# A change to a kernel

A Trainium2 kernel in Tile for eight cores. Each change is traced through the code before it is run; then its result is given, and at the end why.

## The inputs

From the reference program:

~~~python
kernel_name = 'mk_sandwich_d1_jaxref_r4_6f7050'
~~~

The reference program's inputs, by name, type and shape, before any split over the cores:

~~~text
L0_attn_x: bfloat16 [2, 2048, 256]
L0_attn_w_qkv: bfloat16 [256, 768]
L0_attn_w_proj: bfloat16 [256, 256]
L0_attn_q_gamma: bfloat16 [16]
L0_attn_q_beta: bfloat16 [16]
L0_attn_k_gamma: bfloat16 [16]
L0_attn_k_beta: bfloat16 [16]
L0_ffn_router_w: bfloat16 [8, 256]
L0_ffn_experts_bias: bfloat16 [8]
L0_ffn_w1: bfloat16 [8, 256, 512]
L0_ffn_w3: bfloat16 [8, 256, 512]
L0_ffn_w2: bfloat16 [8, 512, 256]
L0_ffn_sw1: bfloat16 [1, 256, 512]
L0_ffn_sw3: bfloat16 [1, 256, 512]
L0_ffn_sw2: bfloat16 [1, 512, 256]
~~~

## The kernel

This version passes the check below.

~~~python
import concourse.bass as bass
import concourse.tile as tile
from concourse import mybir
from concourse.masks import make_identity
F32 = mybir.dt.float32
BF = mybir.dt.bfloat16
U32 = mybir.dt.uint32
ALU = mybir.AluOpType
ACTF = mybir.ActivationFunctionType
AX = mybir.AxisListType
EPS = 1e-5
P = 128
NB = 4
NT = 16
H = 16
D = 16
C = 256
E = 9
HID = 512
def input_shard_spec():
    return {"L0_attn_x": ("core_a", None, None)}
def kernel(tc, ins, outs):
    nc = tc.nc
    out = outs[0]
    x = ins["L0_attn_x"]
    V, S, G, PE, SY = nc.vector, nc.scalar, nc.gpsimd, nc.tensor, nc.sync
    from contextlib import ExitStack
    with ExitStack() as ctx:
        const = ctx.enter_context(tc.sbuf_pool(name="const", bufs=1))
        work = ctx.enter_context(tc.sbuf_pool(name="work", bufs=2))
        small = ctx.enter_context(tc.sbuf_pool(name="small", bufs=4))
        ptp = ctx.enter_context(tc.sbuf_pool(name="ptp", bufs=4))
        pss = ctx.enter_context(tc.psum_pool(name="pss", bufs=2))
        psa = ctx.enter_context(tc.psum_pool(name="psa", bufs=1))
        psm = ctx.enter_context(tc.psum_pool(name="psm", bufs=3))
        pid = SY.partition_id()
        wqkv = const.tile([P, 2, 768], BF, name="wqkv")
        S.dma_start(out=wqkv[:], in_=ins["L0_attn_w_qkv"][:, :].rearrange("(c p) n -> p c n", p=P))
        xt = []
        for j in range(4):
            t = const.tile([P, 4, C], BF, name=f"x{j}")
            off = ((pid + j) % 4) * 512
            SY.dma_start(out=t[:], in_=x[0, bass.ds(off, 512), :].rearrange("(p n) d -> p n d", n=4))
            xt.append(t)
        gq = const.tile([P, D], BF, name="gq")
        bq = const.tile([P, D], BF, name="bq")
        gk = const.tile([P, D], BF, name="gk")
        S.dma_start(out=gq[:], in_=ins["L0_attn_q_gamma"][:].partition_broadcast(P))
        S.dma_start(out=bq[:], in_=ins["L0_attn_q_beta"][:].partition_broadcast(P))
        S.dma_start(out=gk[:], in_=ins["L0_attn_k_gamma"][:].partition_broadcast(P))
        ebias = const.tile([P, 8], BF, name="ebias")
        S.dma_start(out=ebias[:], in_=ins["L0_ffn_experts_bias"][:].partition_broadcast(P))
        rw = const.tile([8, C], BF, name="rw")
        S.dma_start(out=rw[:], in_=ins["L0_ffn_router_w"][:, :])
        wp = const.tile([P, 2, C], BF, name="wp")
        S.dma_start(out=wp[:], in_=ins["L0_attn_w_proj"][:, :].rearrange("(c p) n -> p c n", p=P))
        ident = const.tile([P, P], BF, name="ident")
        make_identity(nc, ident[:])
        cen = const.tile([P, 2, P], BF, name="cen")
        V.memset(cen[:], -1.0 / C)
        V.tensor_tensor(cen[:, 0, :], cen[:, 0, :], ident[:], ALU.add)
        nhalf = const.tile([P, 1], F32, name="nhalf")
        G.memset(nhalf[:], -0.5)
        iota8 = const.tile([P, 8], F32, name="iota8")
        G.iota(iota8[:], [[1, 8]], base=0, channel_multiplier=0, allow_small_or_imprecise_dtypes=True)
        tiny = const.tile([P, 1], F32, name="tiny")
        G.memset(tiny[:], 1e-12)
        KT = const.tile([P, 4, 2048], BF, name="KT")
        QT = const.tile([P, 4, 512], BF, name="QT")
        VA = const.tile([P, NT, H, D + 1], BF, name="VA")
        G.memset(VA[:, :, :, D], 1.0)
        kaug = [const.tile([P, H, 32], BF, name=f"kaug{i}") for i in range(2)]
        qaug = [const.tile([P, H, 32], BF, name=f"qaug{i}") for i in range(2)]
        for i in range(2):
            V.memset(kaug[i][:].bitcast(U32), 0)
            V.memset(kaug[i][:, :, D], 1.0)
            V.memset(qaug[i][:].bitcast(U32), 0)
        wc = const.tile([P, 2, 768], BF, name="wc")
        for co in range(2):
            for (lo, n) in ((0, 512), (512, 256)):
                pw = psm.tile([P, 512], F32, name="m")
                for ci in range(2):
                    PE.matmul(pw[:, :n], lhsT=cen[:, 0 if ci == co else 1, :], rhs=wqkv[:, ci, lo:lo + n],
                              start=ci == 0, stop=ci == 1)
                if lo == 0:
                    mw = small.tile([P, 32], F32, name="mw")
                    V.tensor_reduce(mw[:], pw[:].rearrange("p (h d) -> p h d", d=D), AX.X, ALU.add)
                    mw2 = small.tile([P, 32], F32, name="mw2")
                    V.tensor_scalar(mw2[:], mw[:], 1.0 / D, None, ALU.mult)
                    V.tensor_tensor(wc[:, co, :512].rearrange("p (h d) -> p h d", d=D),
                                    pw[:].rearrange("p (h d) -> p h d", d=D),
                                    mw2[:].unsqueeze(2).broadcast_to([P, 32, D]), ALU.subtract)
                else:
                    S.copy(wc[:, co, 512:], pw[:, :256])
        qa = const.tile([P, D], F32, name="qa")
        qb = const.tile([P, D], F32, name="qb")
        V.scalar_tensor_tensor(qa[:], gq[:], 0.25, gk[:], ALU.mult, ALU.mult)
        V.scalar_tensor_tensor(qb[:], bq[:], 0.25, gk[:], ALU.mult, ALU.mult)
        rwT = const.tile([P, 2, 8], BF, name="rwT")
        prw = psm.tile([P, 2, 8], BF, name="m")
        for c in range(2):
            PE.transpose(prw[:, c, :], rw[:, c * P:(c + 1) * P], ident[:8, :8])
        V.tensor_copy(rwT[:], prw[:])
        def rstd_act(dst, src):
            l = small.tile(list(src.shape), F32, name="lnv")
            S.activation(l[:], src, ACTF.Ln)
            S.activation(dst, l[:], ACTF.Exp, scale=-0.5)
        def keys(tb):
            j, n = tb // 4, tb % 4
            xs = xt[j][:, n, :]
            st = small.tile([P, 6], F32, name="st")
            V.bn_stats(st[:], xs)
            mv = small.tile([P, 2], F32, name="mv")
            V.bn_aggr(mv[:], st[:])
            ex = small.tile([P, 1], F32, name="ex")
            V.tensor_scalar(ex[:], mv[:, 1:2], EPS, EPS, ALU.add, ALU.mult)
            px = psm.tile([P, 2, P], BF, name="m")
            for c in range(2):
                PE.transpose(px[:, c, :], xs[:, c * P:(c + 1) * P], ident[:])
            xT = work.tile([P, 2, P], BF, name="xT")
            V.tensor_copy(xT[:], px[:])
            pk = psm.tile([P, 512], F32, name="m")
            for c in range(2):
                PE.matmul(pk[:], lhsT=xT[:, c, :], rhs=wc[:, c, 256:768], start=c == 0, stop=c == 1)
            sq = work.tile([P, C], F32, name="sq")
            S.activation(sq[:], pk[:, :C], ACTF.Square)
            own = tb < NB
            vr = small.tile([P, H + 1], F32, name="vr")
            ss = small.tile([P, H], F32, name="ss")
            V.tensor_reduce(ss[:], sq[:].rearrange("p (h d) -> p h d", d=D), AX.X, ALU.add)
            V.tensor_scalar(vr[:, :H], ss[:], 1.0 / D, ex[:], ALU.mult, ALU.add)
            V.tensor_scalar(vr[:, H:], mv[:, 1:2], EPS, None, ALU.add)
            rs = small.tile([P, H + 1], F32, name="rs")
            rstd_act(rs[:], vr[:])
            ka = kaug[tb % 2]
            V.tensor_tensor(ka[:, :, :D], pk[:, :C].rearrange("p (h d) -> p h d", d=D),
                            rs[:, :H].unsqueeze(2).broadcast_to([P, H, D]), ALU.mult)
            V.tensor_scalar(VA[:, tb, :, :D], pk[:, C:].rearrange("p (h d) -> p h d", d=D), rs[:, H:], None, ALU.mult)
            pt = psm.tile([P, 4, P], BF, name="m")
            for g in range(4):
                PE.transpose(pt[:, g, :], ka[:, 4 * g:4 * g + 4, :].rearrange("p h d -> p (h d)"), ident[:])
            V.tensor_copy(KT[:, :, tb * P:(tb + 1) * P], pt[:])
            if own:
                pq = psm.tile([P, 512], F32, name="m")
                for c in range(2):
                    PE.matmul(pq[:, :C], lhsT=xT[:, c, :], rhs=wc[:, c, :256], start=c == 0, stop=c == 1)
                sq = work.tile([P, C], F32, name="sq")
                S.activation(sq[:], pq[:, :C], ACTF.Square)
                ss = small.tile([P, H], F32, name="ss")
                V.tensor_reduce(ss[:], sq[:].rearrange("p (h d) -> p h d", d=D), AX.X, ALU.add)
                vq = small.tile([P, H], F32, name="vq")
                V.tensor_scalar(vq[:], ss[:], 1.0 / D, ex[:], ALU.mult, ALU.add)
                rq = small.tile([P, H], F32, name="rq")
                rstd_act(rq[:], vq[:])
                q1 = work.tile([P, H, D], F32, name="q1")
                V.tensor_tensor(q1[:], pq[:, :C].rearrange("p (h d) -> p h d", d=D),
                                rq[:].unsqueeze(2).broadcast_to([P, H, D]), ALU.mult)
                G.tensor_tensor(q1[:], q1[:], qa[:].unsqueeze(1).broadcast_to([P, H, D]), ALU.mult)
                G.tensor_tensor(q1[:], q1[:], qb[:].unsqueeze(1).broadcast_to([P, H, D]), ALU.add)
                qt = qaug[tb % 2]
                V.tensor_copy(qt[:, :, :D], q1[:])
                q2 = work.tile([P, H, D], F32, name="q2")
                S.activation(q2[:], q1[:], ACTF.Square)
                n2 = small.tile([P, H], F32, name="n2")
                V.tensor_reduce(n2[:], q2[:], AX.X, ALU.add)
                ln2 = small.tile([P, H], F32, name="ln2")
                S.activation(ln2[:], n2[:], ACTF.Ln, scale=16.0, bias=tiny[:])
                mb = small.tile([P, H], F32, name="mb")
                S.activation(mb[:], ln2[:], ACTF.Exp, scale=0.5)
                V.tensor_scalar(qt[:, :, D], mb[:], -1.0, None, ALU.mult)
                pt = psm.tile([P, 4, P], BF, name="m")
                for g in range(4):
                    PE.transpose(pt[:, g, :], qt[:, 4 * g:4 * g + 4, :].rearrange("p h d -> p (h d)"), ident[:])
                V.tensor_copy(QT[:, :, tb * P:(tb + 1) * P], pt[:])
        w1 = const.tile([P, E, 2, HID], BF, name="w1")
        w3 = const.tile([P, E, 2, HID], BF, name="w3")
        w2 = const.tile([P, E, 4, C], BF, name="w2")
        def load_expert(e):
            if e == 8:
                a, b, c = ins["L0_ffn_sw1"][0, :, :], ins["L0_ffn_sw3"][0, :, :], ins["L0_ffn_sw2"][0, :, :]
            else:
                a, b, c = ins["L0_ffn_w1"][e, :, :], ins["L0_ffn_w3"][e, :, :], ins["L0_ffn_w2"][e, :, :]
            SY.dma_start(out=w1[:, e], in_=a.rearrange("(c p) h -> p c h", p=P))
            SY.dma_start(out=w3[:, e], in_=b.rearrange("(c p) h -> p c h", p=P))
            SY.dma_start(out=w2[:, e], in_=c.rearrange("(k p) d -> p k d", p=P))
        def attn_tb(n, tb, av):
            for p in range(2):
                s = pss.tile([P, 1024], F32, name="s")
                for g in range(4):
                    for b in range(2):
                        r = 2 * p + b
                        PE.matmul(s[:, b * 512 + g * P:b * 512 + (g + 1) * P],
                                  lhsT=KT[32 * r:32 * r + 32, g, tb * P:(tb + 1) * P],
                                  rhs=QT[32 * r:32 * r + 32, g, n * P:(n + 1) * P], start=True, stop=True)
                pt = ptp.tile([P, 1024], BF, name="pt")
                S.activation(pt[:], s[:], ACTF.Exp)
                for b in range(2):
                    for g in range(4):
                        h = 4 * g + 2 * p + b
                        PE.matmul(av[:, h, :], lhsT=pt[:, b * 512 + g * P:b * 512 + (g + 1) * P],
                                  rhs=VA[:, tb, h, :], start=(tb == 0 and p == 0 and b == 0 and g == 0),
                                  stop=(tb == NT - 1), skip_group_check=True)
        def rstd_pool(dst, var):
            ve = small.tile([P, 1], F32, name="ve")
            G.tensor_scalar(ve[:], var, EPS, None, ALU.add)
            G.tensor_tensor(dst, ve[:], nhalf[:], ALU.pow)
        def ln_stats(src):
            st = small.tile([P, 6], F32, name="lst")
            V.bn_stats(st[:], src)
            mv = small.tile([P, 2], F32, name="lmv")
            V.bn_aggr(mv[:], st[:])
            rs = small.tile([P, 1], F32, name="lrs")
            rstd_pool(rs[:], mv[:, 1:2])
            return mv, rs
        def moe(n, av):
            rec = small.tile([P, H], F32, name="rec")
            V.reciprocal(rec[:], av[:, :, D])
            o = work.tile([P, H, D], BF, name="o")
            V.tensor_tensor(o[:], av[:, :, :D], rec[:].unsqueeze(2).broadcast_to([P, H, D]), ALU.mult)
            po = psm.tile([P, 2, P], BF, name="m")
            for c in range(2):
                PE.transpose(po[:, c, :], o[:, 8 * c:8 * c + 8, :].rearrange("p h d -> p (h d)"), ident[:])
            oT = work.tile([P, 2, P], BF, name="oT")
            V.tensor_copy(oT[:], po[:])
            pp = psm.tile([P, 512], F32, name="m")
            for c in range(2):
                PE.matmul(pp[:, :C], lhsT=oT[:, c, :], rhs=wp[:, c, :], start=c == 0, stop=c == 1)
            mv, rs = ln_stats(pp[:, :C])
            t = work.tile([P, C], F32, name="t")
            V.tensor_scalar(t[:], pp[:, :C], mv[:, 0:1], rs[:], ALU.subtract, ALU.mult)
            x1 = work.tile([P, C], F32, name="x1")
            V.tensor_tensor(x1[:], t[:], xt[0][:, n, :], ALU.add)
            mv, rs = ln_stats(x1[:])
            xn = work.tile([P, C], F32, name="xn")
            V.tensor_scalar(xn[:], x1[:], mv[:, 0:1], rs[:], ALU.subtract, ALU.mult)
            xh = work.tile([P, 2, C], BF, name="xh")
            V.tensor_copy(xh[:, 0, :], xn[:])
            V.tensor_tensor(xh[:, 1, :], xn[:], xh[:, 0, :], ALU.subtract)
            px = psm.tile([P, 4, P], BF, name="m")
            for i in range(2):
                for c in range(2):
                    PE.transpose(px[:, 2 * i + c, :], xh[:, i, c * P:(c + 1) * P], ident[:])
            xT = work.tile([P, 4, P], BF, name="x2T")
            V.tensor_copy(xT[:], px[:])
            yield
            pl = psm.tile([P, 512], F32, name="m")
            for i in range(4):
                PE.matmul(pl[:, :8], lhsT=xT[:, i, :], rhs=rwT[:, i % 2, :], start=i == 0, stop=i == 3)
            lg = small.tile([P, 8], F32, name="lg")
            V.tensor_tensor(lg[:], pl[:, :8], ebias[:], ALU.add)
            mx = small.tile([P, 8], F32, name="mx")
            V.max(mx[:], lg[:])
            ix = small.tile([P, 8], U32, name="ix")
            V.max_index(ix[:], mx[:], lg[:])
            ixf = small.tile([P, 2], F32, name="ixf")
            V.tensor_copy(ixf[:], ix[:, 0:2])
            dl = small.tile([P, 1], F32, name="dl")
            V.tensor_tensor(dl[:], mx[:, 0:1], mx[:, 1:2], ALU.subtract)
            th0 = small.tile([P, 1], F32, name="th0")
            S.activation(th0[:], dl[:], ACTF.Tanh, scale=0.5)
            wa = small.tile([P, 1], F32, name="wa")
            V.tensor_scalar(wa[:], th0[:], 1.0, 0.25, ALU.add, ALU.mult)
            wb = small.tile([P, 1], F32, name="wb")
            V.tensor_scalar(wb[:], wa[:], -1.0, 0.5, ALU.mult, ALU.add)
            cw1 = small.tile([P, 8], F32, name="cw1")
            V.tensor_scalar(cw1[:], iota8[:], ixf[:, 0:1], wa[:], ALU.is_equal, ALU.mult)
            cw2 = small.tile([P, 8], F32, name="cw2")
            V.tensor_scalar(cw2[:], iota8[:], ixf[:, 1:2], wb[:], ALU.is_equal, ALU.mult)
            cw = small.tile([P, 8], F32, name="cw")
            V.tensor_tensor(cw[:], cw1[:], cw2[:], ALU.add)
            yield
            acc = work.tile([P, C], F32, name="acc")
            for ei, e in enumerate([8] + list(range(8))):
                h = work.tile([P, 4, P], BF, name="h")
                for half in range(2):
                    gu = psm.tile([P, 2, 2, P], F32, name="m")
                    for wi, w in enumerate((w1, w3)):
                        for k in range(2):
                            hb = 2 * half + k
                            for c in range(2):
                                PE.matmul(gu[:, wi, k, :], lhsT=w[:, e, c, hb * P:(hb + 1) * P], rhs=xT[:, c, :],
                                          start=c == 0, stop=c == 1)
                    th = work.tile([P, 2, P], F32, name="th")
                    S.activation(th[:], gu[:, 0], ACTF.Tanh, scale=0.5)
                    sg = work.tile([P, 2, P], F32, name="sg")
                    V.scalar_tensor_tensor(sg[:], th[:], 1.0, gu[:, 0], ALU.add, ALU.mult)
                    V.tensor_tensor(h[:, 2 * half:2 * half + 2, :], sg[:], gu[:, 1], ALU.mult)
                    yield
                py = psm.tile([P, 512], F32, name="m")
                for k in range(4):
                    PE.matmul(py[:, :C], lhsT=h[:, k, :], rhs=w2[:, e, k, :], start=k == 0, stop=k == 3)
                if ei == 0:
                    V.tensor_scalar(acc[:], py[:, :C], 0.5, None, ALU.mult)
                else:
                    V.scalar_tensor_tensor(acc[:], py[:, :C], cw[:, e:e + 1], acc[:], ALU.mult, ALU.add)
            mv, rs = ln_stats(acc[:])
            t = work.tile([P, C], F32, name="t")
            V.tensor_scalar(t[:], acc[:], mv[:, 0:1], rs[:], ALU.subtract, ALU.mult)
            mine = work.tile([P, C], BF, name="mine")
            V.tensor_tensor(mine[:], t[:], x1[:], ALU.add)
            every = work.tile([P, 8, C], BF, name="every", bufs=4)
            with tc.collective(replica_groups=[list(range(8))], shared_outs=[every[:]], sems=1) as cc:
                (recv,) = cc.sems
                cc.remote_dma_broadcast_einops(every[:], mine[:], remote_sem=recv, repeat="R p f -> S p R f")
                cc.wait_inc(recv, 16, acquire=[every[:]])
            SY.dma_start(out=out[:, :, :].flatten().rearrange("(r p n d) -> n p r d", r=8, p=P, n=4)[n], in_=every[:])
        prev = None
        for n in range(NB):
            av = psa.tile([P, H, D + 1], F32, name="av")
            for tb in range(NT):
                if n == 0:
                    if tb == 0:
                        keys(0)
                    if tb + 1 < NT:
                        keys(tb + 1)
                    if tb >= 4 and tb - 4 < E:
                        load_expert([8, 0, 1, 2, 3, 4, 5, 6, 7][tb - 4])
                attn_tb(n, tb, av)
                if prev is not None:
                    for _ in range(2 if tb < 6 else 1):
                        next(prev, None)
            if prev is not None:
                for _ in prev:
                    pass
            prev = moe(n, av)
        for _ in prev:
            pass
~~~

## The check

Each version is built for the chip and then run in the instruction-level simulator with its race detector on. The run must end, and the outputs must be finite and agree with the reference within bounds. A version can fail by a data race, a semaphore race, a deadlock, NaN or inf, wrong values, a read of memory that it has not written, or a refusal by the build. The simulator fills memory that was never written with NaN and refuses most reads of bytes that still belong to an earlier tile. Tile gives a tile its slot at its first write; tiles of one tag take their slots in the order in which the code first writes them, while other ready work may be reordered; a deadlock over slots is found when the kernel is built.

## Change 1, to the kernel above

~~~diff
--- before.py
+++ after.py
@@ -2,12 +2,16 @@
 import concourse.tile as tile
 from concourse import mybir
 from concourse.masks import make_identity
+from contextlib import ExitStack
 F32 = mybir.dt.float32
 BF = mybir.dt.bfloat16
+HF = mybir.dt.float16
 U32 = mybir.dt.uint32
+I32 = mybir.dt.int32
 ALU = mybir.AluOpType
 ACTF = mybir.ActivationFunctionType
 AX = mybir.AxisListType
+ET = mybir.EngineType
 EPS = 1e-5
 P = 128
 NB = 4
@@ -17,6 +21,7 @@
 C = 256
 E = 9
 HID = 512
+RSQRT_MAGIC = float(0x5F3759DF)
 def input_shard_spec():
     return {"L0_attn_x": ("core_a", None, None)}
 def kernel(tc, ins, outs):
@@ -24,7 +29,6 @@
     out = outs[0]
     x = ins["L0_attn_x"]
     V, S, G, PE, SY = nc.vector, nc.scalar, nc.gpsimd, nc.tensor, nc.sync
-    from contextlib import ExitStack
     with ExitStack() as ctx:
         const = ctx.enter_context(tc.sbuf_pool(name="const", bufs=1))
         work = ctx.enter_context(tc.sbuf_pool(name="work", bufs=2))
@@ -32,7 +36,8 @@
         ptp = ctx.enter_context(tc.sbuf_pool(name="ptp", bufs=4))
         pss = ctx.enter_context(tc.psum_pool(name="pss", bufs=2))
         psa = ctx.enter_context(tc.psum_pool(name="psa", bufs=1))
-        psm = ctx.enter_context(tc.psum_pool(name="psm", bufs=3))
+        psg = ctx.enter_context(tc.psum_pool(name="psg", bufs=2))
+        psy = ctx.enter_context(tc.psum_pool(name="psy", bufs=1))
         pid = SY.partition_id()
         wqkv = const.tile([P, 2, 768], BF, name="wqkv")
         S.dma_start(out=wqkv[:], in_=ins["L0_attn_w_qkv"][:, :].rearrange("(c p) n -> p c n", p=P))
@@ -48,133 +53,156 @@
         S.dma_start(out=gq[:], in_=ins["L0_attn_q_gamma"][:].partition_broadcast(P))
         S.dma_start(out=bq[:], in_=ins["L0_attn_q_beta"][:].partition_broadcast(P))
         S.dma_start(out=gk[:], in_=ins["L0_attn_k_gamma"][:].partition_broadcast(P))
-        ebias = const.tile([P, 8], BF, name="ebias")
-        S.dma_start(out=ebias[:], in_=ins["L0_ffn_experts_bias"][:].partition_broadcast(P))
-        rw = const.tile([8, C], BF, name="rw")
-        S.dma_start(out=rw[:], in_=ins["L0_ffn_router_w"][:, :])
-        wp = const.tile([P, 2, C], BF, name="wp")
-        S.dma_start(out=wp[:], in_=ins["L0_attn_w_proj"][:, :].rearrange("(c p) n -> p c n", p=P))
         ident = const.tile([P, P], BF, name="ident")
         make_identity(nc, ident[:])
+        identh = const.tile([P, P], HF, name="identh")
+        V.tensor_copy(identh[:], ident[:])
         cen = const.tile([P, 2, P], BF, name="cen")
         V.memset(cen[:], -1.0 / C)
         V.tensor_tensor(cen[:, 0, :], cen[:, 0, :], ident[:], ALU.add)
+        KT = const.tile([P, 4, 2048], HF, name="KT")
+        QT = const.tile([P, 4, 512], HF, name="QT")
+        VA = const.tile([P, NT, H, D + 1], HF, name="VA")
+        kaug = [const.tile([P, H, 32], HF, name=f"kaug{i}") for i in range(2)]
+        qaug = const.tile([P, H, 32], HF, name="qaug")
+        for t in kaug + [qaug]:
+            G.memset(t[:].bitcast(U32), 0)
+        for i in range(2):
+            G.memset(kaug[i][:, :, D], 1.0)
+        G.memset(VA[:, :, :, D], 1.0)
         nhalf = const.tile([P, 1], F32, name="nhalf")
         G.memset(nhalf[:], -0.5)
         iota8 = const.tile([P, 8], F32, name="iota8")
         G.iota(iota8[:], [[1, 8]], base=0, channel_multiplier=0, allow_small_or_imprecise_dtypes=True)
-        tiny = const.tile([P, 1], F32, name="tiny")
-        G.memset(tiny[:], 1e-12)
-        KT = const.tile([P, 4, 2048], BF, name="KT")
-        QT = const.tile([P, 4, 512], BF, name="QT")
-        VA = const.tile([P, NT, H, D + 1], BF, name="VA")
-        G.memset(VA[:, :, :, D], 1.0)
-        kaug = [const.tile([P, H, 32], BF, name=f"kaug{i}") for i in range(2)]
-        qaug = [const.tile([P, H, 32], BF, name=f"qaug{i}") for i in range(2)]
-        for i in range(2):
-            V.memset(kaug[i][:].bitcast(U32), 0)
-            V.memset(kaug[i][:, :, D], 1.0)
-            V.memset(qaug[i][:].bitcast(U32), 0)
-        wc = const.tile([P, 2, 768], BF, name="wc")
+        wc = const.tile([P, 2, 768], HF, name="wc")
         for co in range(2):
             for (lo, n) in ((0, 512), (512, 256)):
-                pw = psm.tile([P, 512], F32, name="m")
+                pw = psg.tile([P, 512], F32, name="gu") if lo == 0 else psy.tile([P, 512], F32, name="y")
                 for ci in range(2):
                     PE.matmul(pw[:, :n], lhsT=cen[:, 0 if ci == co else 1, :], rhs=wqkv[:, ci, lo:lo + n],
                               start=ci == 0, stop=ci == 1)
                 if lo == 0:
+                    pwh = pw[:].rearrange("p (h d) -> p h d", d=D)
                     mw = small.tile([P, 32], F32, name="mw")
-                    V.tensor_reduce(mw[:], pw[:].rearrange("p (h d) -> p h d", d=D), AX.X, ALU.add)
-                    mw2 = small.tile([P, 32], F32, name="mw2")
-                    V.tensor_scalar(mw2[:], mw[:], 1.0 / D, None, ALU.mult)
-                    V.tensor_tensor(wc[:, co, :512].rearrange("p (h d) -> p h d", d=D),
-                                    pw[:].rearrange("p (h d) -> p h d", d=D),
-                                    mw2[:].unsqueeze(2).broadcast_to([P, 32, D]), ALU.subtract)
+                    V.tensor_reduce(mw[:], pwh, AX.X, ALU.add)
+                    V.scalar_tensor_tensor(wc[:, co, :512].rearrange("p (h d) -> p h d", d=D),
+                                           mw[:].unsqueeze(2).broadcast_to([P, 32, D]), -1.0 / D, pwh,
+                                           ALU.mult, ALU.add)
                 else:
                     S.copy(wc[:, co, 512:], pw[:, :256])
         qa = const.tile([P, D], F32, name="qa")
         qb = const.tile([P, D], F32, name="qb")
         V.scalar_tensor_tensor(qa[:], gq[:], 0.25, gk[:], ALU.mult, ALU.mult)
         V.scalar_tensor_tensor(qb[:], bq[:], 0.25, gk[:], ALU.mult, ALU.mult)
-        rwT = const.tile([P, 2, 8], BF, name="rwT")
-        prw = psm.tile([P, 2, 8], BF, name="m")
-        for c in range(2):
-            PE.transpose(prw[:, c, :], rw[:, c * P:(c + 1) * P], ident[:8, :8])
-        V.tensor_copy(rwT[:], prw[:])
-        def rstd_act(dst, src):
-            l = small.tile(list(src.shape), F32, name="lnv")
-            S.activation(l[:], src, ACTF.Ln)
-            S.activation(dst, l[:], ACTF.Exp, scale=-0.5)
-        def keys(tb):
-            j, n = tb // 4, tb % 4
-            xs = xt[j][:, n, :]
-            st = small.tile([P, 6], F32, name="st")
-            V.bn_stats(st[:], xs)
-            mv = small.tile([P, 2], F32, name="mv")
-            V.bn_aggr(mv[:], st[:])
-            ex = small.tile([P, 1], F32, name="ex")
-            V.tensor_scalar(ex[:], mv[:, 1:2], EPS, EPS, ALU.add, ALU.mult)
-            px = psm.tile([P, 2, P], BF, name="m")
+        am = small.tile([P, 1], F32, name="am")
+        V.tensor_reduce(am[:], qa[:], AX.X, ALU.max, apply_absolute_value=True)
+        bm = small.tile([P, 1], F32, name="bm")
+        V.tensor_reduce(bm[:], qb[:], AX.X, ALU.add, apply_absolute_value=True)
+        negm = const.tile([P, 1], F32, name="negm")
+        V.tensor_scalar(am[:], am[:], 4.0, bm[:], ALU.mult, ALU.add)
+        V.tensor_scalar(negm[:], am[:], -4.0, None, ALU.mult)
+        V.tensor_copy(qaug[:, :, D], negm[:].broadcast_to([P, H]))
+        def rsqrt(dst, v, shape):
+            y = small.tile(shape, F32, name="ry")
+            V.tensor_scalar(y[:].bitcast(I32), v.bitcast(I32), -0.5, RSQRT_MAGIC, ALU.mult, ALU.add)
+            for it in range(3):
+                a = small.tile(shape, F32, name="ra")
+                V.scalar_tensor_tensor(a[:], y[:], -0.5, y[:], ALU.mult, ALU.mult)
+                V.tensor_tensor(a[:], a[:], v, ALU.mult)
+                y2 = small.tile(shape, F32, name="ry")
+                V.scalar_tensor_tensor(dst if it == 2 else y2[:], a[:], 1.5, y[:], ALU.add, ALU.mult)
+                y = y2
+        mvs = const.tile([P, NT, 2], F32, name="mvs")
+        exs = const.tile([P, NT], F32, name="exs")
+        def stats(j):
+            for n in range(4):
+                st = small.tile([P, 6], F32, name="st")
+                V.bn_stats(st[:], xt[j][:, n, :])
+                V.bn_aggr(mvs[:, 4 * j + n, :], st[:])
+            V.tensor_scalar(exs[:, 4 * j:4 * j + 4], mvs[:, 4 * j:4 * j + 4, 1], EPS, EPS, ALU.add, ALU.mult)
+        xTs = {}
+        def xpose(pr):
+            px = psy.tile([P, 2, 2, P], BF, name="y")
+            for i in range(2):
+                tb = 2 * pr + i
+                for c in range(2):
+                    PE.transpose(px[:, c, i, :], xt[tb // 4][:, tb % 4, c * P:(c + 1) * P], ident[:])
+            xT = work.tile([P, 2, 2, P], BF, name="xT")
+            V.tensor_copy(xT[:], px[:])
+            xTs[pr] = xT
+        def kpair(pr):
+            xpose(pr)
+            xT = xTs[pr]
+            yield
+            pk = []
+            sq = work.tile([P, 2, C], F32, name="sq")
+            for i in range(2):
+                t = psg.tile([P, 512], F32, name="gu")
+                for c in range(2):
+                    PE.matmul(t[:], lhsT=xT[:, c, i, :], rhs=wc[:, c, 256:768], start=c == 0, stop=c == 1)
+                S.activation(sq[:, i, :], t[:, :C], ACTF.Square)
+                pk.append(t)
+            vr = small.tile([P, 2, H + 1], F32, name="vr")
+            ss = small.tile([P, 2, H], F32, name="ss")
+            V.tensor_reduce(ss[:], sq[:].rearrange("p i (h d) -> p i h d", d=D), AX.X, ALU.add)
+            V.scalar_tensor_tensor(vr[:, :, :H], ss[:], 1.0 / D,
+                                   exs[:, 2 * pr:2 * pr + 2].unsqueeze(2).broadcast_to([P, 2, H]), ALU.mult, ALU.add)
+            V.tensor_scalar(vr[:, :, H], mvs[:, 2 * pr:2 * pr + 2, 1], EPS, None, ALU.add)
+            rs = small.tile([P, 2, H + 1], F32, name="rs")
+            rsqrt(rs[:], vr[:], [P, 2, H + 1])
+            yield
+            for i in range(2):
+                tb = 2 * pr + i
+                V.tensor_tensor(kaug[i][:, :, :D], pk[i][:, :C].rearrange("p (h d) -> p h d", d=D),
+                                rs[:, i, :H].unsqueeze(2).broadcast_to([P, H, D]), ALU.mult)
+                V.tensor_scalar(VA[:, tb, :, :D], pk[i][:, C:].rearrange("p (h d) -> p h d", d=D),
+                                rs[:, i, H:], None, ALU.mult)
+            yield
+            pt = psy.tile([P, 4, 2, P], HF, name="y")
+            for i in range(2):
+                for g in range(4):
+                    PE.transpose(pt[:, g, i, :], kaug[i][:, 4 * g:4 * g + 4, :].rearrange("p h d -> p (h d)"), identh[:])
+            V.tensor_copy(KT[:, :, pr * 256:(pr + 1) * 256].rearrange("p g (i t) -> p g i t", i=2), pt[:])
+            yield
+        def qblock(n, xT, i):
+            pq = psg.tile([P, 512], F32, name="gu")
             for c in range(2):
-                PE.transpose(px[:, c, :], xs[:, c * P:(c + 1) * P], ident[:])
-            xT = work.tile([P, 2, P], BF, name="xT")
-            V.tensor_copy(xT[:], px[:])
-            pk = psm.tile([P, 512], F32, name="m")
-            for c in range(2):
-                PE.matmul(pk[:], lhsT=xT[:, c, :], rhs=wc[:, c, 256:768], start=c == 0, stop=c == 1)
-            sq = work.tile([P, C], F32, name="sq")
-            S.activation(sq[:], pk[:, :C], ACTF.Square)
-            own = tb < NB
-            vr = small.tile([P, H + 1], F32, name="vr")
-            ss = small.tile([P, H], F32, name="ss")
+                PE.matmul(pq[:, :C], lhsT=xT[:, c, i, :], rhs=wc[:, c, :256], start=c == 0, stop=c == 1)
+            sq = work.tile([P, C], F32, name="sqq")
+            S.activation(sq[:], pq[:, :C], ACTF.Square)
+            ss = small.tile([P, H], F32, name="ssq")
             V.tensor_reduce(ss[:], sq[:].rearrange("p (h d) -> p h d", d=D), AX.X, ALU.add)
-            V.tensor_scalar(vr[:, :H], ss[:], 1.0 / D, ex[:], ALU.mult, ALU.add)
-            V.tensor_scalar(vr[:, H:], mv[:, 1:2], EPS, None, ALU.add)
-            rs = small.tile([P, H + 1], F32, name="rs")
-            rstd_act(rs[:], vr[:])
-            ka = kaug[tb % 2]
-            V.tensor_tensor(ka[:, :, :D], pk[:, :C].rearrange("p (h d) -> p h d", d=D),
-                            rs[:, :H].unsqueeze(2).broadcast_to([P, H, D]), ALU.mult)
-            V.tensor_scalar(VA[:, tb, :, :D], pk[:, C:].rearrange("p (h d) -> p h d", d=D), rs[:, H:], None, ALU.mult)
-            pt = psm.tile([P, 4, P], BF, name="m")
+            vq = small.tile([P, H], F32, name="vq")
+            V.tensor_scalar(vq[:], ss[:], 1.0 / D, exs[:, n:n + 1], ALU.mult, ALU.add)
+            rq = small.tile([P, H], F32, name="rq")
+            rsqrt(rq[:], vq[:], [P, H])
+            q1 = work.tile([P, H, D], F32, name="q1")
+            V.tensor_tensor(q1[:], pq[:, :C].rearrange("p (h d) -> p h d", d=D),
+                            rq[:].unsqueeze(2).broadcast_to([P, H, D]), ALU.mult)
+            yield
+            V.tensor_tensor(q1[:], q1[:], qa[:].unsqueeze(1).broadcast_to([P, H, D]), ALU.mult)
+            V.tensor_tensor(qaug[:, :, :D], q1[:], qb[:].unsqueeze(1).broadcast_to([P, H, D]), ALU.add)
+            pt = psy.tile([P, 4, P], HF, name="y")
             for g in range(4):
-                PE.transpose(pt[:, g, :], ka[:, 4 * g:4 * g + 4, :].rearrange("p h d -> p (h d)"), ident[:])
-            V.tensor_copy(KT[:, :, tb * P:(tb + 1) * P], pt[:])
-            if own:
-                pq = psm.tile([P, 512], F32, name="m")
-                for c in range(2):
-                    PE.matmul(pq[:, :C], lhsT=xT[:, c, :], rhs=wc[:, c, :256], start=c == 0, stop=c == 1)
-                sq = work.tile([P, C], F32, name="sq")
-                S.activation(sq[:], pq[:, :C], ACTF.Square)
-                ss = small.tile([P, H], F32, name="ss")
-                V.tensor_reduce(ss[:], sq[:].rearrange("p (h d) -> p h d", d=D), AX.X, ALU.add)
-                vq = small.tile([P, H], F32, name="vq")
-                V.tensor_scalar(vq[:], ss[:], 1.0 / D, ex[:], ALU.mult, ALU.add)
-                rq = small.tile([P, H], F32, name="rq")
-                rstd_act(rq[:], vq[:])
-                q1 = work.tile([P, H, D], F32, name="q1")
-                V.tensor_tensor(q1[:], pq[:, :C].rearrange("p (h d) -> p h d", d=D),
-                                rq[:].unsqueeze(2).broadcast_to([P, H, D]), ALU.mult)
-                G.tensor_tensor(q1[:], q1[:], qa[:].unsqueeze(1).broadcast_to([P, H, D]), ALU.mult)
-                G.tensor_tensor(q1[:], q1[:], qb[:].unsqueeze(1).broadcast_to([P, H, D]), ALU.add)
-                qt = qaug[tb % 2]
-                V.tensor_copy(qt[:, :, :D], q1[:])
-                q2 = work.tile([P, H, D], F32, name="q2")
-                S.activation(q2[:], q1[:], ACTF.Square)
-                n2 = small.tile([P, H], F32, name="n2")
-                V.tensor_reduce(n2[:], q2[:], AX.X, ALU.add)
-                ln2 = small.tile([P, H], F32, name="ln2")
-                S.activation(ln2[:], n2[:], ACTF.Ln, scale=16.0, bias=tiny[:])
-                mb = small.tile([P, H], F32, name="mb")
-                S.activation(mb[:], ln2[:], ACTF.Exp, scale=0.5)
-                V.tensor_scalar(qt[:, :, D], mb[:], -1.0, None, ALU.mult)
-                pt = psm.tile([P, 4, P], BF, name="m")
-                for g in range(4):
-                    PE.transpose(pt[:, g, :], qt[:, 4 * g:4 * g + 4, :].rearrange("p h d -> p (h d)"), ident[:])
-                V.tensor_copy(QT[:, :, tb * P:(tb + 1) * P], pt[:])
+                PE.transpose(pt[:, g, :], qaug[:, 4 * g:4 * g + 4, :].rearrange("p h d -> p (h d)"), identh[:])
+            V.tensor_copy(QT[:, :, n * P:(n + 1) * P], pt[:])
+            yield
+        ebias = const.tile([P, 8], BF, name="ebias")
+        rw = const.tile([8, C], BF, name="rw")
+        rwT = const.tile([P, 2, 8], HF, name="rwT")
+        wp = const.tile([P, 2, C], BF, name="wp")
         w1 = const.tile([P, E, 2, HID], BF, name="w1")
         w3 = const.tile([P, E, 2, HID], BF, name="w3")
         w2 = const.tile([P, E, 4, C], BF, name="w2")
+        def load_misc():
+            SY.dma_start(out=wp[:], in_=ins["L0_attn_w_proj"][:, :].rearrange("(c p) n -> p c n", p=P))
+            SY.dma_start(out=ebias[:], in_=ins["L0_ffn_experts_bias"][:].partition_broadcast(P))
+            SY.dma_start(out=rw[:], in_=ins["L0_ffn_router_w"][:, :])
+        def router_w():
+            prw = psy.tile([P, 2, 8], BF, name="y")
+            for c in range(2):
+                PE.transpose(prw[:, c, :], rw[:, c * P:(c + 1) * P], ident[:8, :8])
+            V.tensor_copy(rwT[:], prw[:])
         def load_expert(e):
             if e == 8:
                 a, b, c = ins["L0_ffn_sw1"][0, :, :], ins["L0_ffn_sw3"][0, :, :], ins["L0_ffn_sw2"][0, :, :]
@@ -183,46 +211,52 @@
             SY.dma_start(out=w1[:, e], in_=a.rearrange("(c p) h -> p c h", p=P))
             SY.dma_start(out=w3[:, e], in_=b.rearrange("(c p) h -> p c h", p=P))
             SY.dma_start(out=w2[:, e], in_=c.rearrange("(k p) d -> p k d", p=P))
-        def attn_tb(n, tb, av):
-            for p in range(2):
-                s = pss.tile([P, 1024], F32, name="s")
+        avs = {}
+        def qk(i):
+            n, tb, p = i // 32, (i // 2) % 16, i % 2
+            s = pss.tile([P, 1024], F32, name="s")
+            for g in range(4):
+                for b in range(2):
+                    r = 2 * p + b
+                    PE.matmul(s[:, b * 512 + g * P:b * 512 + (g + 1) * P],
+                              lhsT=KT[32 * r:32 * r + 32, g, tb * P:(tb + 1) * P],
+                              rhs=QT[32 * r:32 * r + 32, g, n * P:(n + 1) * P], start=True, stop=True)
+            return s
+        def av(i, pt):
+            n, tb, p = i // 32, (i // 2) % 16, i % 2
+            if i % 32 == 0:
+                avs[n] = psa.tile([P, H, D + 1], F32, name="av")
+            a = avs[n]
+            for b in range(2):
                 for g in range(4):
-                    for b in range(2):
-                        r = 2 * p + b
-                        PE.matmul(s[:, b * 512 + g * P:b * 512 + (g + 1) * P],
-                                  lhsT=KT[32 * r:32 * r + 32, g, tb * P:(tb + 1) * P],
-                                  rhs=QT[32 * r:32 * r + 32, g, n * P:(n + 1) * P], start=True, stop=True)
-                pt = ptp.tile([P, 1024], BF, name="pt")
-                S.activation(pt[:], s[:], ACTF.Exp)
-                for b in range(2):
-                    for g in range(4):
-                        h = 4 * g + 2 * p + b
-                        PE.matmul(av[:, h, :], lhsT=pt[:, b * 512 + g * P:b * 512 + (g + 1) * P],
-                                  rhs=VA[:, tb, h, :], start=(tb == 0 and p == 0 and b == 0 and g == 0),
-                                  stop=(tb == NT - 1), skip_group_check=True)
-        def rstd_pool(dst, var):
-            ve = small.tile([P, 1], F32, name="ve")
-            G.tensor_scalar(ve[:], var, EPS, None, ALU.add)
-            G.tensor_tensor(dst, ve[:], nhalf[:], ALU.pow)
+                    h = 4 * g + 2 * p + b
+                    PE.matmul(a[:, h, :], lhsT=pt[:, b * 512 + g * P:b * 512 + (g + 1) * P],
+                              rhs=VA[:, tb, h, :], start=(i % 32 == 0 and b == 0 and g == 0),
+                              stop=(tb == NT - 1), skip_group_check=True)
         def ln_stats(src):
             st = small.tile([P, 6], F32, name="lst")
             V.bn_stats(st[:], src)
             mv = small.tile([P, 2], F32, name="lmv")
             V.bn_aggr(mv[:], st[:])
+            ve = small.tile([P, 1], F32, name="ve")
+            G.tensor_scalar(ve[:], mv[:, 1:2], EPS, None, ALU.add)
             rs = small.tile([P, 1], F32, name="lrs")
-            rstd_pool(rs[:], mv[:, 1:2])
+            G.tensor_tensor(rs[:], ve[:], nhalf[:], ALU.pow)
             return mv, rs
-        def moe(n, av):
+        def moe(n):
+            a = avs[n]
             rec = small.tile([P, H], F32, name="rec")
-            V.reciprocal(rec[:], av[:, :, D])
-            o = work.tile([P, H, D], BF, name="o")
-            V.tensor_tensor(o[:], av[:, :, :D], rec[:].unsqueeze(2).broadcast_to([P, H, D]), ALU.mult)
-            po = psm.tile([P, 2, P], BF, name="m")
+            V.reciprocal(rec[:], a[:, :, D])
+            o = work.tile([P, H, D], HF, name="o")
+            V.tensor_tensor(o[:], a[:, :, :D], rec[:].unsqueeze(2).broadcast_to([P, H, D]), ALU.mult)
+            yield
+            po = psy.tile([P, 2, P], HF, name="y")
             for c in range(2):
-                PE.transpose(po[:, c, :], o[:, 8 * c:8 * c + 8, :].rearrange("p h d -> p (h d)"), ident[:])
-            oT = work.tile([P, 2, P], BF, name="oT")
+                PE.transpose(po[:, c, :], o[:, 8 * c:8 * c + 8, :].rearrange("p h d -> p (h d)"), identh[:])
+            oT = work.tile([P, 2, P], HF, name="oT")
             V.tensor_copy(oT[:], po[:])
-            pp = psm.tile([P, 512], F32, name="m")
+            yield
+            pp = psy.tile([P, 512], F32, name="y")
             for c in range(2):
                 PE.matmul(pp[:, :C], lhsT=oT[:, c, :], rhs=wp[:, c, :], start=c == 0, stop=c == 1)
             mv, rs = ln_stats(pp[:, :C])
@@ -230,22 +264,21 @@
             V.tensor_scalar(t[:], pp[:, :C], mv[:, 0:1], rs[:], ALU.subtract, ALU.mult)
             x1 = work.tile([P, C], F32, name="x1")
             V.tensor_tensor(x1[:], t[:], xt[0][:, n, :], ALU.add)
+            yield
+            yield
             mv, rs = ln_stats(x1[:])
-            xn = work.tile([P, C], F32, name="xn")
+            xn = work.tile([P, C], HF, name="xn")
             V.tensor_scalar(xn[:], x1[:], mv[:, 0:1], rs[:], ALU.subtract, ALU.mult)
-            xh = work.tile([P, 2, C], BF, name="xh")
-            V.tensor_copy(xh[:, 0, :], xn[:])
-            V.tensor_tensor(xh[:, 1, :], xn[:], xh[:, 0, :], ALU.subtract)
-            px = psm.tile([P, 4, P], BF, name="m")
+            yield
+            px = psy.tile([P, 2, P], HF, name="y")
+            for c in range(2):
+                PE.transpose(px[:, c, :], xn[:, c * P:(c + 1) * P], identh[:])
+            xT = work.tile([P, 2, P], HF, name="x2T")
+            V.tensor_copy(xT[:], px[:])
+            yield
+            pl = psy.tile([P, 512], F32, name="y")
             for i in range(2):
-                for c in range(2):
-                    PE.transpose(px[:, 2 * i + c, :], xh[:, i, c * P:(c + 1) * P], ident[:])
-            xT = work.tile([P, 4, P], BF, name="x2T")
-            V.tensor_copy(xT[:], px[:])
-            yield
-            pl = psm.tile([P, 512], F32, name="m")
-            for i in range(4):
-                PE.matmul(pl[:, :8], lhsT=xT[:, i, :], rhs=rwT[:, i % 2, :], start=i == 0, stop=i == 3)
+                PE.matmul(pl[:, :8], lhsT=xT[:, i, :], rhs=rwT[:, i, :], start=i == 0, stop=i == 1)
             lg = small.tile([P, 8], F32, name="lg")
             V.tensor_tensor(lg[:], pl[:, :8], ebias[:], ALU.add)
             mx = small.tile([P, 8], F32, name="mx")
@@ -256,43 +289,56 @@
             V.tensor_copy(ixf[:], ix[:, 0:2])
             dl = small.tile([P, 1], F32, name="dl")
             V.tensor_tensor(dl[:], mx[:, 0:1], mx[:, 1:2], ALU.subtract)
-            th0 = small.tile([P, 1], F32, name="th0")
-            S.activation(th0[:], dl[:], ACTF.Tanh, scale=0.5)
-            wa = small.tile([P, 1], F32, name="wa")
-            V.tensor_scalar(wa[:], th0[:], 1.0, 0.25, ALU.add, ALU.mult)
-            wb = small.tile([P, 1], F32, name="wb")
-            V.tensor_scalar(wb[:], wa[:], -1.0, 0.5, ALU.mult, ALU.add)
-            cw1 = small.tile([P, 8], F32, name="cw1")
-            V.tensor_scalar(cw1[:], iota8[:], ixf[:, 0:1], wa[:], ALU.is_equal, ALU.mult)
-            cw2 = small.tile([P, 8], F32, name="cw2")
-            V.tensor_scalar(cw2[:], iota8[:], ixf[:, 1:2], wb[:], ALU.is_equal, ALU.mult)
-            cw = small.tile([P, 8], F32, name="cw")
-            V.tensor_tensor(cw[:], cw1[:], cw2[:], ALU.add)
-            yield
+            wts = {}
+            def weights():
+                th0 = small.tile([P, 1], F32, name="th0")
+                S.activation(th0[:], dl[:], ACTF.Tanh, scale=0.5)
+                wa = small.tile([P, 1], F32, name="wa")
+                V.tensor_scalar(wa[:], th0[:], 1.0, 0.25, ALU.add, ALU.mult)
+                wb = small.tile([P, 1], F32, name="wb")
+                V.tensor_scalar(wb[:], wa[:], -1.0, 0.5, ALU.mult, ALU.add)
+                cw1 = small.tile([P, 8], F32, name="cw1")
+                V.tensor_scalar(cw1[:], iota8[:], ixf[:, 0:1], wa[:], ALU.is_equal, ALU.mult)
+                cw2 = small.tile([P, 8], F32, name="cw2")
+                V.tensor_scalar(cw2[:], iota8[:], ixf[:, 1:2], wb[:], ALU.is_equal, ALU.mult)
+                cw = small.tile([P, 8], F32, name="cw")
+                V.tensor_tensor(cw[:], cw1[:], cw2[:], ALU.add)
+                wts["cw"] = cw
             acc = work.tile([P, C], F32, name="acc")
-            for ei, e in enumerate([8] + list(range(8))):
+            def down(ei, e, h):
+                py = psy.tile([P, 512], F32, name="y")
+                for k in range(4):
+                    PE.matmul(py[:, :C], lhsT=h[:, k, :], rhs=w2[:, e, k, :], start=k == 0, stop=k == 3)
+                if ei == 0:
+                    V.tensor_scalar(acc[:], py[:, :C], 0.5, None, ALU.mult)
+                else:
+                    V.scalar_tensor_tensor(acc[:], py[:, :C], wts["cw"][:, e:e + 1], acc[:], ALU.mult, ALU.add)
+            order = [8] + list(range(8))
+            pend = None
+            for ei, e in enumerate(order):
                 h = work.tile([P, 4, P], BF, name="h")
                 for half in range(2):
-                    gu = psm.tile([P, 2, 2, P], F32, name="m")
+                    gu = psg.tile([P, 2, 2, P], F32, name="gu")
                     for wi, w in enumerate((w1, w3)):
                         for k in range(2):
                             hb = 2 * half + k
                             for c in range(2):
                                 PE.matmul(gu[:, wi, k, :], lhsT=w[:, e, c, hb * P:(hb + 1) * P], rhs=xT[:, c, :],
                                           start=c == 0, stop=c == 1)
+                    if half == 1 and pend is not None:
+                        down(*pend)
+                        pend = None
                     th = work.tile([P, 2, P], F32, name="th")
                     S.activation(th[:], gu[:, 0], ACTF.Tanh, scale=0.5)
+                    if ei == 0 and half == 0:
+                        weights()
                     sg = work.tile([P, 2, P], F32, name="sg")
                     V.scalar_tensor_tensor(sg[:], th[:], 1.0, gu[:, 0], ALU.add, ALU.mult)
                     V.tensor_tensor(h[:, 2 * half:2 * half + 2, :], sg[:], gu[:, 1], ALU.mult)
                     yield
-                py = psm.tile([P, 512], F32, name="m")
-                for k in range(4):
-                    PE.matmul(py[:, :C], lhsT=h[:, k, :], rhs=w2[:, e, k, :], start=k == 0, stop=k == 3)
-                if ei == 0:
-                    V.tensor_scalar(acc[:], py[:, :C], 0.5, None, ALU.mult)
-                else:
-                    V.scalar_tensor_tensor(acc[:], py[:, :C], cw[:, e:e + 1], acc[:], ALU.mult, ALU.add)
+                pend = (ei, e, h)
+            yield
+            down(*pend)
             mv, rs = ln_stats(acc[:])
             t = work.tile([P, C], F32, name="t")
             V.tensor_scalar(t[:], acc[:], mv[:, 0:1], rs[:], ALU.subtract, ALU.mult)
@@ -304,24 +350,64 @@
                 cc.remote_dma_broadcast_einops(every[:], mine[:], remote_sem=recv, repeat="R p f -> S p R f")
                 cc.wait_inc(recv, 16, acquire=[every[:]])
             SY.dma_start(out=out[:, :, :].flatten().rearrange("(r p n d) -> n p r d", r=8, p=P, n=4)[n], in_=every[:])
-        prev = None
-        for n in range(NB):
-            av = psa.tile([P, H, D + 1], F32, name="av")
-            for tb in range(NT):
-                if n == 0:
-                    if tb == 0:
-                        keys(0)
-                    if tb + 1 < NT:
-                        keys(tb + 1)
-                    if tb >= 4 and tb - 4 < E:
-                        load_expert([8, 0, 1, 2, 3, 4, 5, 6, 7][tb - 4])
-                attn_tb(n, tb, av)
-                if prev is not None:
-                    for _ in range(2 if tb < 6 else 1):
-                        next(prev, None)
-            if prev is not None:
-                for _ in prev:
-                    pass
-            prev = moe(n, av)
-        for _ in prev:
-            pass
+        def drain(gen):
+            for _ in gen:
+                pass
+        stats(0)
+        k0 = kpair(0)
+        next(k0)
+        q0 = qblock(0, xTs[0], 0)
+        next(k0)
+        next(q0)
+        drain(q0)
+        drain(k0)
+        load_misc()
+        def phase0_side():
+            for pr in range(1, 8):
+                if pr % 2 == 0:
+                    stats(pr // 2)
+                g = kpair(pr)
+                next(g)
+                if pr == 1:
+                    keep = [xTs[0], xTs[1]]
+                yield
+                for _ in g:
+                    yield
+                if pr == 1:
+                    yield from qblock(1, xTs[0], 1)
+                load_expert([8, 0, 1, 2, 3, 4, 5][pr - 1])
+            router_w()
+            load_expert(6)
+            load_expert(7)
+            yield
+        total = NB * 32
+        with tc.manual_schedule(engines={ET.PE, ET.Activation}):
+            side = phase0_side()
+            extra = []
+            s_next = qk(0)
+            pts = {}
+            for i in range(total):
+                s_cur = s_next
+                if i + 1 < total:
+                    s_next = qk(i + 1)
+                pt = ptp.tile([P, 1024], BF, name="pt")
+                S.activation(pt[:], s_cur[:], ACTF.Exp)
+                pts[i] = pt
+                next(side, None)
+                if i - 1 in pts:
+                    av(i - 1, pts.pop(i - 1))
+                if i % 32 == 31 and i + 1 < total:
+                    av(i, pts.pop(i))
+                    drain(side)
+                    n = i // 32
+                    side = moe(n)
+                    if n + 2 < NB:
+                        def chain(m, q):
+                            yield from m
+                            yield from q
+                        xpose(1) if n == 0 else None
+                        side = chain(qblock(n + 2, xTs[1], n), side)
+            if total - 1 in pts:
+                av(total - 1, pts.pop(total - 1))
+            drain(side)
+            drain(moe(NB - 1))
~~~

### Trace

1. The diff in order.
 - Imports and constants: `HF`, `I32`, `ET`, `RSQRT_MAGIC`.
 - PSUM pools: `psm` (3) becomes `psg` (2, tag `gu`) and `psy` (1, tag `y`).
 - Constants: `KT`, `QT`, `VA`, `kaug`, `wc` become fp16. There is one `qaug`, plus `identh`. The memsets move to GpSimd.
 - Weight fold: `mw` is used directly in one `scalar_tensor_tensor`.
 - Softmax bound: `negm` replaces the per-row bound.
 - `rsqrt`: integer seed and three Newton trips, tags `ry` and `ra`.
 - `stats`, `xpose`, `kpair`, `qblock` replace `keys`, two token blocks at a time.
 - `load_misc` and `router_w` are new, and `rwT` is fp16.
 - `qk` and `av` replace `attn_tb`, with index `i` split into `n, tb, p`.
 - `moe`: `o`, `oT`, `xn`, `xT` become fp16, `down` is delayed, and more yields are added.
 - Driver: prologue, `phase0_side`, then 128 steps under `manual_schedule` for PE and Activation.

2. PSUM space. `pss` has 2 tiles of 4096 B, which is 4 banks. `av` is 16*17*4 = 1088 B, 1 bank. `psg` takes 2 and `psy` takes 1. The sum is 8, the number the Trainium skill gives in its PSUM page. The largest `y` tile is `[P, 4, 2, P]` fp16 = 2048 B, exactly one bank. It fits.

3. Prologue slots. `next(k0)` twice writes two `gu` tiles, `pk[0]` and `pk[1]`. Then `next(q0)` wants a third for `pq`. Can `pk[0]` be released? Its last readers are the `kaug` and `VA` writes of the third stage of `kpair`, later in the code. They need `pk` and `rs`, neither of which comes from `pq`. This part is outside the manual schedule, so that ready vector work may go first. No cycle. `pt` of `qblock` then takes the `y` slot ahead of `pt` of `kpair`, and `V.tensor_copy(QT...)` frees it.

4. `rsqrt`. `V.tensor_scalar(y[:].bitcast(I32), v.bitcast(I32), -0.5, RSQRT_MAGIC, ...)` computes in fp32, so a seed loses low integer bits. The three Newton trips absorb that. `a = -0.5*y*y`, `a *= v`, `(a+1.5)*y` is the right step. On the third trip `y2` is never written, so it takes no slot. Values close.

5. Bound. With k normalised to length at most 4, the score is at most 4*(4*max|qa| + sum|qb|), and `negm` is its negative. The fp16 rounding of `negm` is the same for every key of a row and cancels in the division. Closed, barring extreme gammas.

6. `av` bank reuse. `avs[1]` is first written by `av(32)`, at trip 33. `chain(qblock(2,...), moe(0))` reaches `V.reciprocal(rec[:], a[:, :, D])` only at trip 34. Does the PE wait on itself? Those vector reads depend on `av(31)` alone. VectorE is not in `{ET.PE, ET.Activation}`, so they can be taken earlier. No cycle.

7. `QT`. Block 1 is written in `qblock(1, ...)` during side calls 5 and 6, trips 4 and 5. `qk(32)` is issued at trip 31. Block 2 is written at trip 33 and read by `qk(64)` at trip 63. Block 3 follows the same pattern. All are written before use. `xTs[1]` is rebuilt by `xpose(1)` before it is passed on, so its old slot is not read.

8. `KT` against `qk`, by hand. The prologue writes pair 0, columns 0 to 255. Question: is pair 1 (columns 256 to 511) written before `qk(4)`, for which `tb = (4 // 2) % 16 = 2`? In a trip the order is `s_next = qk(i + 1)`, then the exp, then `next(side, None)`.
 - Trip 0: `qk(1)`. Side call 1 runs `next(g)`, which is `xpose(1)`, and stops at `yield`.
 - Trip 1: `qk(2)`. Call 2 writes the two `pk` and runs `rsqrt`.
 - Trip 2: `qk(3)`. Call 3 writes `kaug` and `VA`.
 - Trip 3: `qk(4)` is issued here, reading `KT[..., g, 256:384]`. Only afterwards does call 4 run the transposes and `V.tensor_copy(KT[:, :, pr * 256:(pr + 1) * 256]...)` for pr = 1.
 So the first read of columns 256 to 383 stands before their first write.

9. Can reordering repair this? Dependencies follow trace order. The read by `qk(4)` comes first, so the later `KT` copy becomes a write after a read and waits for it. In addition, PE is in the manual set, so the transposes that make `pt` stay behind `qk(4)` on the PE. The read therefore precedes the write on every schedule. No memset covers `KT`; the only write of it traced before `qk(4)` is pair 0.

10. Middle and last pairs. After pair 1, `yield from qblock(1, ...)` takes calls 5 and 6, and pair 2 takes calls 7 to 10. Its `KT` copy falls at trip 9, while `qk(8)` is issued at trip 7. Pair 4 takes calls 15 to 18: copy at trip 17, read by `qk(16)` at trip 15. Pair 7 takes calls 27 to 30: copy at trip 29, read by `qk(28)` at trip 27. Every pair from 1 to 7 is late.

11. `VA` for contrast. Pair 1 is written at call 3, trip 2, and `av(4)` is issued at trip 5. Pair 2 is written at call 9, trip 8; `av(8)` is issued at trip 9. Pair 7 is written at trip 28, and `av(28)` at trip 29. In order; only `KT` lags.

12. Mixed 2-byte operands: `xT` bf16 with `wc` fp16, `pt` bf16 with `VA` fp16, `oT` fp16 with `wp` bf16, `w` bf16 with `xT` fp16. The Trainium skill does not say that two different 2-byte types may not meet in one matmul. Transposes keep input and output types equal (`identh` with fp16, `ident` with bf16). Some risk of a refusal stays, with no line for it.

13. `moe` slots. `down(*pend)` for `ei` runs after the second `gu` of `ei + 1`, and `h` has two slots, so both live values fit. `weights()` runs at `ei == 0`, before any `down` with `ei > 0` uses `wts["cw"]`. The collective is unchanged.

14. Weighing. The certain fault is the `qk(4)` read of `KT[:, g, 256:384]` before any write. Those bytes hold the simulator's NaN fill. The cause is a read of memory never written. A build refusal over operand types is only possible. The forecast is a failure at that read.

Verdict before the run: it reads memory that it has not written, or goes out of bounds (chance of passing: 4 in 100).

### Result

The version read memory that it had not written, or went out of bounds.

~~~text
concourse.bass_interp.WorkerFailure: Worker process crashed during simulation: 1 (exit code 1), 2 (exit code 1), 3 (exit code 1), 4 (exit code 1), 5 (exit code 1), 6 (exit code 1), 7 (exit code 1), 8 (exit code 1)
Worker 1 raised RuntimeError: Attempt to read data for sbuf tensor KT_146 (id: 17) accessed memory that's uninitialized
(The other workers' errors are in this exception's `raised`, and on stderr.)
~~~

## Trying a fix

Steps 8 to 10 found this fault: the uninitialized read of `KT_146` in the message is a `qk` read ahead of its pair's copy, first `qk(4)`. `VA` and `QT` keep order. The repair must advance side calls by three, pair 2's lag, without disturbing their order.

~~~diff
--- before.py
+++ after.py
@@ -384,4 +384,6 @@
         with tc.manual_schedule(engines={ET.PE, ET.Activation}):
             side = phase0_side()
+            for _ in range(3):
+                next(side)
             extra = []
             s_next = qk(0)
~~~

Before `qk(4*pr)` the side has now had 3 + 4*pr - 1 = 4*pr + 2 calls. Pair 1 needs 4, every later pair exactly 4*pr + 2, so all copies precede their reads. The order of `gu`, `y` and `xT` tiles within the side is unchanged, and no space is added. The remaining risk is what the crash hid: fp16 routing accuracy; it is moderate. Chance of passing: 83 in 100.

The patched version passed the check.

The run confirms the cause and shows that three calls are enough; by the count above, two would leave pair 2 late. It was not a run on a chip. The patch cures the order: each `KT` copy now precedes its first `qk` read, for pairs 2 to 7 with no call to spare. In return, the PE and Activation work of pair 1's first two stages now stands before `qk(0)`; the third stage is vector work and is not held to that order. "must advance side calls by three" is too strong: `next(side, None)` ahead of `qk(i + 1)`, with `qblock(1, ...)` behind the pair loop and `xpose(0)` called again just before it, would by count also put each copy first. That form was not run.

## Why change 1 failed

The deciding rule is this: a read traced before the first write of its bytes depends on no writer, so nothing makes it wait. The kernel before the change was protected because it called `keys(tb + 1)` before `attn_tb(n, tb, av)`.

On a chip (not run) the code would make `qk` use leftover SBUF bytes as keys, giving wrong scores.

The trace in hindsight. Steps 8, 9 and 10 decided it, and their counts hold on recount. Step 1 is too broad in one remark: `V.memset(cen[:], -1.0 / C)` stays on VectorE, so not all memsets move to GpSimd. Its "two token blocks at a time" holds for `xpose` and `kpair` only: `stats` takes four blocks and `qblock` one. Nothing rests on either remark.

The patched version settles step 12 for the build and simulator only: mixed bf16 and fp16 matmul operands stand there unchanged. It also leaves standing the prologue slot order of step 3 and the `av` bank reuse of step 6. Both steps leaned on the scheduler taking ready vector work early, which the passing run bears out.

To carry over. When a producer becomes a generator advanced once per trip beside a prefetching consumer, tabulate for each block the trip of the stage that writes the data against the trip that issues its first read, including their order inside one trip.
